# A change to a kernel

A Trainium2 kernel in raw Bass. Each change is traced through the code before it is run; then its result is given, and at the end why.

## The inputs

From the reference program:

~~~python
kernel_name = 'mk_gnn_ffn_d1_gnn_r8_321a0a'
~~~

The reference program's inputs, by name, type and shape:

~~~text
x: float32 [6250, 512]
src: int32 [106250]
dst: int32 [106250]
L0_gnn_W_self: float32 [512, 512]
L0_gnn_b_self: float32 [512]
L0_gnn_W_neigh: float32 [512, 512]
L0_gnn_gamma: float32 [512]
L0_gnn_beta: float32 [512]
L0_gnn_alpha: float32 []
L0_ffn_gate_weight: float32 [16, 512]
L0_ffn_w1: float32 [16, 256, 512]
L0_ffn_w2: float32 [16, 512, 256]
~~~

## The kernel

This version passes the check below. Parts that the changes do not touch are left out, as marked.

~~~python
import concourse.bass as bass
from concourse import mybir
from contextlib import ExitStack
P = 128
N, D, EXPERTS, FF = 6250, 512, 16, 256
EDGES = 106250
CHUNKS = D // P
TILES = -(-N // P)
TAIL = N - (TILES - 1) * P
# ... lines 10 to 22 stand in the diff
DUMMY = EXPERTS * CAP
SCALE = 1024.0
# ... lines 25 to 31 stand in the diff
    return CREDIT - ring + i + 1
def masks(q, n):
    return HALF * q + n
class Count:
    def __init__(self, eng, sem, start):
        self.eng, self.sem, self.start, self.n = eng, sem, start, 0
    def link(self, ins):
        ins.then_inc(self.sem, 1)
        self.n += 1
        self.eng.wait_ge(self.sem, self.start + self.n)
class Part:
    def __init__(self, q, par, n=HALF, rows=P):
        self.q, self.par, self.n, self.rows = q, par, n, rows
    def tile(self, b):
        return HALF * self.q + b
def build(nc, x, src, dst, w_self, b_self, w_neigh, gamma, beta, alpha, gate_t, w1_t, w2_t, out):
    f32, f16, bf16, i32 = mybir.dt.float32, mybir.dt.float16, mybir.dt.bfloat16, mybir.dt.int32
    ALU = mybir.AluOpType
    ACT = mybir.ActivationFunctionType
    X = mybir.AxisListType.X
    ds = bass.ds
    ctx = ExitStack()
    with ctx:
        def sem(name):
            return ctx.enter_context(nc.semaphore(name))
        def sems(name, n):
            return [sem(f"{name}{i}") for i in range(n)]
        def sb(name, shape, dt=f32):
            return ctx.enter_context(nc.sbuf_tensor(name, shape, dt))
        table = nc.dram_tensor("table", [N, 2 * D], f16).ap()
        self_d = nc.dram_tensor("self_d", [TILES * P, D], f32).ap()
        bucket = nc.dram_tensor("bucket", [DUMMY + P, 2 * D], f16).ap()
        w1_parts = nc.dram_tensor("w1_parts", [EXPERTS * P, CHUNKS * 2 * FF], f16).ap()
# ... lines 65 to 72 left out
        ident = sb("ident", [P, P])
        identh = sb("identh", [P, P], f16)
        identb = sb("identb", [P, P], bf16)
        ones = sb("ones", [P, P])
        before = sb("before", [P, EXPERTS + 1])
        before16 = sb("before16", [P, P], bf16)
        ones16 = sb("ones16", [P, P], bf16)
# ... lines 80 to 86 stand in the diff
        nmr = sb("nmr", [P, TILES])
        inv = sb("inv", [P, TILES])
        first = sb("first", [P, TILES, EXPERTS], bf16)
        second = sb("second", [P, TILES, EXPERTS], bf16)
        top = sb("top", [P, 2, TILES])
        stats = sb("stats", [P, UNROLL, 6])
        mv = sb("mv", [P, 2 * UNROLL, 2])
# ... lines 94 to 101 left out
        WORK = 18320
        work = sb("work", [P, WORK])
        place = [0]
        def cut(words, start=None):
            if start is not None:
                place[0] = start
            a = place[0]
            place[0] += words
            assert place[0] <= WORK, place[0]
            return work[:, a:a + words]
# ... lines 112 to 142 stand in the diff
        wst = cut((2 * D + EXPERTS) * CHUNKS, RAW_AT)
# ... lines 144 to 150 stand in the diff
        stage = cut(CHUNKS * FF).rearrange("p (c n) -> p c n", c=CHUNKS)
        staged = cut(CHUNKS * FF).bitcast(f16).rearrange("p (c a n) -> p c a n", c=CHUNKS, a=2)
        assert place[0] <= RAW_AT + (2 * D + EXPERTS) * CHUNKS
        D_AT = WORK - 11130
        scaled = cut(2 * D, D_AT).rearrange("p (b n) -> p b n", b=2)
        aggt = cut(2 * D).bitcast(f16).rearrange("p (b a c n) -> p b a c n", b=2, a=2, c=CHUNKS)
        sbuf = cut(2 * D).rearrange("p (b n) -> p b n", b=2)
# ... lines 158 to 167 left out
        row = cut(4 * HALF).bitcast(i32).rearrange("p (h k b) -> p h k b", h=2, k=2)
# ... lines 169 to 194 left out
        after = old[:, STACKED:STACKED + 4 * 448].bitcast(f32)
# ... lines 196 to 200 left out
        mean, y16 = spare[:, 0:FF], spare[:, FF:FF + D]
        ps = ctx.enter_context(nc.psum_tensor("ps", [P, 8, 512], f32))
        def bank16(b, dt=f16):
            return ps[:, b, :].bitcast(dt)
# ... lines 205 to 217 stand in the diff
        d_stat, d_hn, d_gm, d_bt, d_pr, d_lk, d_x1 = [sem(f"d_{n}") for n in ("stat", "hn", "gm", "bt", "pr", "lk", "x1")]
        d_x2, d_x2l, d_t2, d_xt = [sem(f"d_{n}") for n in ("x2", "x2l", "t2", "xt")]
        d_lg, d_mask, d_pos, d_row = [sem(f"d_{n}") for n in ("lg", "mask", "pos", "row")]
        d_sc1, d_sc2 = sems("d_sc1", HALF), sems("d_sc2", HALF)
        e_w1 = sem("e_w1")
        e_cnt, e_n, e_base, e_reach, e_list, e_done, e_fill = [sem(f"e_{n}") for n in
                                                               ("cnt", "n", "base", "reach", "list", "done", "fill")]
        f_x = sems("f_x", RING)
        f_t, f_xt, f_mm, f_hid, f_hot, f_acc, f_end = [sem(f"f_{n}") for n in
                                                      ("t", "xt", "mm", "hid", "hot", "acc", "end")]
        g_w2 = sems("g_w2", 4)
        g_mean, g_tr, g_trs, g_diag, g_y, g_ys, g_rep, g_yst = [sem(f"g_{n}") for n in
                                                               ("mean", "tr", "trs", "diag", "y", "ys", "rep", "yst")]
        g_ex, g_exd, g_soft, g_mixw, g_rt, g_rts, g_o, g_x, g_out = [sem(f"g_{n}") for n in
                                                                     ("ex", "exd", "soft", "mixw", "rt", "rts", "o", "x", "out")]
        v_link, r_link, k_link, p_link, q_link = sem("v_link"), sem("r_link"), sem("k_link"), sem("p_link"), sem("q_link")
# ... lines 234 to 250 left out
        def beside(eng, body):
            with eng.Fori(0, EXPERTS) as it:
                body(it, P, "max")
            with eng.Fori(EXPERTS, 2 * EXPERTS) as it:
                body(it, P, "split")
            with eng.Fori(2 * EXPERTS, TILES - 1) as it:
                body(it, P, None)
# ... lines 258 to 280 stand in the diff
                sp.dma_start(xin[0:rows, b, :], x[ds(i * P, rows), :]).then_inc(a_x[b], 16)
            def store_table(it, b, rows):
                i = UNROLL * it + b
                sp.wait_ge(a_lo, ready(i))
                sp.dma_start(table[ds(i * P, rows), :], tb[0:rows, b, :]).then_inc(a_st[b], 16)
            for b in range(UNROLL):
# ... lines 287 to 291 left out
            for b, (to, what) in enumerate(first_use):
                sp.dma_start(to, what).then_inc(a_st[b], 16)
            sp.dma_start(wn[:, :, :], w_neigh.rearrange("(c p) n -> p c n", p=P)).then_inc(v_st, 16)
            sp.dma_start(ws[:, 0:2, :], w_self[0:2 * P, :].rearrange("(c p) n -> p c n", p=P)).then_inc(c_ss, 16)
            sp.dma_start(ws[:, 2:4, :], w_self[2 * P:, :].rearrange("(c p) n -> p c n", p=P)).then_inc(c_rs, 16)
            with sp.Fori(0, ROUNDS - 1) as it:
                for b in range(UNROLL):
                    load_x(it + 1, b, P)
                    store_table(it, b, P)
            load_x(ROUNDS, 0, TAIL)
            for b in range(UNROLL):
                store_table(ROUNDS - 1, b, P)
# ... lines 304 to 331 stand in the diff
            def load_w1(lo, hi):
                for e in range(lo, hi):
                    sp.dma_start(w1[:, e, :, :, :].rearrange("p c a n -> p (c a n)"), w1_parts[e * P:(e + 1) * P, :]).then_inc(e_w1, 16)
            def load_d(nxt, cur, prev):
                if nxt:
                    for b in range(nxt.n):
                        i = nxt.tile(b)
                        sp.wait_ge(d_h, reuse(i, 2))
                        sp.dma_start(sbuf[0:nxt.rows, b % 2, :], self_d[ds(i * P, nxt.rows), :]).then_inc(d_s[b % 2], 16)
# ... lines 341 to 363 left out
            for e in range(EXPERTS):
                at = sp.value_load(fillrow[0:1, e:e + 1], min_val=e * CAP, max_val=e * CAP + N)
# ... lines 366 to 368 left out
            with sp.Fori(0, SLOTS // RING) as it:
                for b in range(RING):
                    k = RING * it + b
                    at = sp.value_load(rowk[0:1, ds(k, 1)], min_val=0, max_val=DUMMY)
                    sp.wait_ge(f_t, k + 1)
                    sp.dma_start(xf[:, b, :], bucket[ds(at, P), :]).then_inc(f_x[b], 16)
            sp.wait_ge(f_mm, SLOTS + RING)
            for e in range(EXPERTS):
                sp.dma_start(w2[:, e, :, :], w2_t[e, :, :].rearrange("(c p) n -> p c n", p=P)).then_inc(g_w2[e // 4], 16)
            def store_out(it, n, rows):
                for b in range(n):
                    i = UNROLL * it + b
                    sp.wait_ge(g_x, ready(i))
                    sp.dma_start(out[ds(i * P, rows), :], agg[0:rows, ds(i, 1), 0:D]).then_inc(g_out, 16)
            rounds(sp, store_out)
            sp.wait_ge(g_out, 16 * TILES)
        @block.gpsimd
# ... lines 386 to 397 stand in the diff
            pool.memset(top[:, :, :], 0.0)
            pool.memset(first[:, :, :], 0.0)
            pool.memset(second[:, :, :], 0.0)
            pool.memset(mv[:, :, :], 1.0)
            pool.iota(pick[:, :], pattern=[[-1, EXPERTS]], base=EXPERTS, channel_multiplier=0, **loose)
            pool.iota(ecap[:, :], pattern=[[CAP, EXPERTS]], base=0, channel_multiplier=0, **loose)
            pool.iota(steps49[:, :], pattern=[[P, TILES]], base=0, channel_multiplier=0, **loose)
            ln.link(pool.affine_select(out=ident[:, :], in_=ones[:, :], compare_op=ALU.is_equal, fill=0.0, base=0,
                                       pattern=[[-1, P]], channel_multiplier=1))
            pool.tensor_copy(identh[:, :], ident[:, :])
            pool.tensor_copy(identb[:, :], ident[:, :])
            pool.affine_select(out=before[:, :], in_=ones[:, 0:EXPERTS + 1], compare_op=ALU.is_gt, fill=0.0, base=0,
                               pattern=[[1, EXPERTS + 1]], channel_multiplier=-1)
            pool.affine_select(out=before16[:, :], in_=ones16[:, :], compare_op=ALU.is_gt, fill=0.0, base=0,
                               pattern=[[1, P]], channel_multiplier=-1)
            pool.affine_select(out=shift[:, :], in_=ones[0:EXPERTS, 0:EXPERTS + 1], compare_op=ALU.is_equal, fill=0.0,
                               base=-1, pattern=[[1, EXPERTS + 1]], channel_multiplier=-1).then_inc(s_const, 1)
            pool.memset(zero[:, :], 0.0)
            pool.memset(agg[:, DIRTY:TILES, :], 0.0).then_inc(s_zero, 1)
            for s in (a_lo, d_gm, d_bt, d_x2l):
                pool.sem_inc(s, CREDIT)
            def low(it, n, rows):
                for b in range(n):
                    i = UNROLL * it + b
                    pool.wait_ge(a_norm, ready(i))
                    pool.tensor_tensor(tb[0:rows, b, D:2 * D], xs[0:rows, b % HALF, :], tb[0:rows, b, 0:D],
                                       ALU.subtract).then_inc(a_lo, 1)
            rounds(pool, low)
# ... lines 426 to 437 stand in the diff
                               zero[n * share:(n + 1) * share, :].bitcast(f16)).then_inc(done, 16)
            def route(nxt, cur, prev):
                if nxt:
                    r = slice(0, nxt.rows)
                    for b in range(nxt.n):
                        i = nxt.tile(b)
                        slot = agg[r, ds(i, 1), 0:D]
                        pool.wait_ge(d_hn, ready(i))
                        pool.nop(nofuse=True)
                        pool.tensor_tensor(slot, slot, gammab[r, :].unsqueeze(1), ALU.mult).then_inc(d_gm, 1)
                    for b in range(nxt.n):
                        i = nxt.tile(b)
                        slot = agg[r, ds(i, 1), 0:D]
                        pool.wait_ge(d_gm, ready(i))
                        pool.nop(nofuse=True)
                        pool.tensor_tensor(slot, slot, betab[r, :].unsqueeze(1), ALU.add).then_inc(d_bt, 1)
                if prev:
                    pool.wait_ge(d_row, prev.q + 1)
                    pool.nop(nofuse=True)
                    for b in range(prev.n):
                        for k, done in ((0, d_sc1), (1, d_sc2)):
                            pool.indirect_dma_start(
                                out=bucket[:, :], in_=x2[0:prev.rows, b, :], in_offset=None,
                                out_offset=bass.IndirectOffsetOnAxis(ap=row[0:prev.rows, prev.par, k, b:b + 1], axis=0),
# ... lines 462 to 471 left out
            for k, pickd in enumerate((first, second)):
                last = pool.tensor_tensor(mixw[:, k, :, :], pickd[:, :, :], wide(k), ALU.mult)
# ... lines 474 to 477 left out
        def _(act):
            for s in (a_norm, d_sc, d_hi, d_hn, d_pr, d_x2, d_xt, g_rts):
                act.sem_inc(s, CREDIT)
            act.sem_inc(c_xt, 1)
            act.sem_inc(f_hid, RING)
            def norm(it, n, rows):
                for part in halves(it, n, rows):
                    act.wait_ge(a_stat, part.q + 1)
                    for m in range(part.n):
# ... lines 487 to 490 left out
                        act.activation(xs[0:rows, m, :], xin[0:rows, b, :], ACT.Identity,
                                       bias=gb[0:rows, 0, b:b + 1], scale=gs[0:rows, 0, b:b + 1])
                        act.wait_ge(a_st[b], 16 * (it + 1))
                        act.activation(tb[0:rows, b, 0:D], xin[0:rows, b, :], ACT.Identity,
# ... lines 495 to 517 stand in the diff
                def scale(b):
                    i, r = nxt.tile(b), slice(0, nxt.rows)
                    act.wait_ge(d_t, reuse(i, 2))
                    act.nop(nofuse=True)
                    act.activation(scaled[r, b % 2, :].unsqueeze(1), agg[r, ds(i, 1), 0:D], ACT.Copy,
                                   scale=inv[r, ds(i, 1)]).then_inc(d_sc, 1)
                def high(b):
                    i = nxt.tile(b)
                    act.wait_ge(d_t, ready(i))
# ... lines 527 to 529 left out
                def leaky(b):
                    i, r = cur.tile(b), slice(0, cur.rows)
                    slot = agg[r, ds(i, 1), 0:D]
# ... lines 533 to 551 left out
                if nxt:
                    act.wait_ge(d_stat, nxt.q + 1)
                    act.nop(nofuse=True)
                    for b in range(nxt.n):
                        i, r, c = nxt.tile(b), slice(0, nxt.rows), b
                        slot = agg[r, ds(i, 1), 0:D]
                        act.activation(slot, slot, ACT.Identity, bias=gb[r, nxt.par, c:c + 1],
                                       scale=gs[r, nxt.par, c:c + 1]).then_inc(d_hn, 1)
                if cur:
# ... lines 561 to 564 left out
                    def norm2(b):
# ... lines 566 to 570 left out
                        slot = agg[r, ds(i, 1), 0:D]
# ... lines 572 to 589 left out
            with act.Fori(0, SLOTS // RING) as it:
                for b in range(RING):
                    k = RING * it + b
                    act.wait_ge(f_mm, RING + k + 1)
                    act.wait_ge(f_acc, k + 1)
                    act.activation(hid[:, b, :], ps[:, 3 + b, 0:FF], ACT.Silu, scale=wscale[:, 7:8]).then_inc(f_hid, 1)
            act.wait_ge(g_tr, 1)
            act.copy(es2[:, 0:2 * EXPERTS], ps[:, 7, 0:2 * EXPERTS]).then_inc(g_trs, 1)
            def mix(it, n, rows):
                for b in range(n):
                    i = UNROLL * it + b
                    act.wait_ge(g_rt, ready(i))
                    act.wait_ge(g_o, reuse(i, 2))
                    act.copy(mixt[:, b % 2, 0:rows], ps[:, 1 + b % 2, 0:rows]).then_inc(g_rts, 1)
            rounds(act, mix)
        @block.tensor
# ... lines 606 to 612 stand in the diff
            pe.sem_inc(f_t, RING)
            pe.sem_inc(f_acc, RING)
# ... lines 615 to 636 stand in the diff
                pe.wait_ge(w_diag, turns)
                pe.matmul(ps[:, 6, 256:256 + 2 * n], ones[0:n, :], wpow[0:n, 4:4 + 2 * n], start=True, stop=True).then_inc(w_bc, 1)
            powers(3, wmax[:, 0:3], 1)
            pe.wait_ge(b_done, 1)
            def split_mm(to, left, right, n):
                last = None
                for c in range(n):
                    for a, w in ((0, 0), (0, 1), (1, 0)):
                        last = pe.matmul(to, left(a, c), right(w, c), start=c == 0 and a == 0 and w == 0,
                                         stop=c == n - 1 and a == 1)
# ... lines 647 to 662 stand in the diff
                for k in range(2 * CHUNKS):
                    last = pe.transpose(bank16(4)[:, k * P:k * P + rows], cxp[0:rows, k * P:(k + 1) * P], identh[0:rows, 0:rows])
                last.then_inc(c_t, 1)
            def side_project(i, rows):
                pe.wait_ge(c_xt, i + 2)
# ... lines 668 to 679 stand in the diff
                body(it, P, "max")
            powers(1, wmax[:, 2:3], 2)
            with pe.Fori(EXPERTS, TILES - 1) as it:
                body(it, P, None)
# ... lines 684 to 689 stand in the diff
                    i, r = nxt.tile(b), nxt.rows
                    pe.wait_ge(d_sc, ready(i))
                    pe.wait_ge(d_lo, reuse(i, 2))
                    for c in range(CHUNKS):
                        last = pe.transpose(ps[:, b % 2, c * P:c * P + r], scaled[0:r, b % 2, c * P:(c + 1) * P],
                                            ident[0:r, 0:r])
                    last.then_inc(d_t, 1)
                def project(b):
                    i, r = nxt.tile(b), nxt.rows
                    pe.wait_ge(d_lo, ready(i))
# ... lines 700 to 702 left out
                def turn_x2(b):
# ... lines 704 to 706 left out
                    for k in range(2 * CHUNKS):
                        last = pe.transpose(bank16(4 + b % 2)[:, k * P:k * P + r], x2[0:r, b, k * P:(k + 1) * P],
                                            identh[0:r, 0:r])
                    last.then_inc(d_t2, 1)
                def gate(b):
                    i, r = cur.tile(b), cur.rows
                    pe.wait_ge(d_xt, ready(i))
                    at = (cur.par * HALF + b) * EXPERTS
# ... lines 715 to 747 left out
            def turn(it, b):
# ... lines 749 to 781 left out
            for c in range(FF // P):
                last = pe.transpose(ps[:, 7, c * EXPERTS:(c + 1) * EXPERTS], mean[0:EXPERTS, c * P:(c + 1) * P],
# ... lines 784 to 786 left out
            for e in range(EXPERTS):
                if e % 4 == 0:
                    pe.wait_ge(g_w2[e // 4], 16 * 4)
                for c in range(FF // P):
                    last = pe.matmul(ps[0:EXPERTS, 0, :], diag[:, c, e, :], w2[:, e, c, :],
# ... lines 792 to 815 left out
        def _(dve):
            for s in (d_lo, d_h, d_lk, d_x1, g_x):
                dve.sem_inc(s, CREDIT)
            dve.sem_inc(c_sum, 2)
            dve.sem_inc(c_s, 1)
            dve.sem_inc(v_max, 1)
            dve.sem_inc(v_lo, 1)
# ... lines 823 to 857 stand in the diff
            MAGIC = 0x5f3759df
            CHAIN = 12
            def rstd_chain(ln, cols):
                v, g, f = var[:, 0:cols], guess[:, 0:cols], fix[:, 0:cols]
                ln.link(dve.tensor_scalar(f.bitcast(i32), v.bitcast(i32), 1, None, ALU.logical_shift_right))
                ln.link(dve.tensor_scalar(g.bitcast(i32), f.bitcast(i32), -1.0, float(MAGIC), ALU.mult, ALU.add))
                for _ in range(3):
# ... lines 865 to 868 left out
            def norm_a(it, n, rows):
                for part in halves(it, n, rows):
                    ln = Count(dve, v_link, count + part.q * A_LINKS)
                    r, c0 = slice(0, rows), part.par * HALF
                    for m in range(part.n):
                        b = c0 + m
                        dve.wait_ge(a_x[b], 16 * (it + 1))
                        last = dve.bn_stats(stats[r, m, :], xin[r, b, :])
                    ln.link(last)
                    dve.nop(nofuse=True)
                    for m in range(part.n):
                        last = dve.bn_aggr(mv[r, m, :], stats[r, m, :])
# ... lines 881 to 883 left out
                    at = ds(part.q * HALF, part.n)
# ... lines 885 to 910 left out
            for b in range(UNROLL):
                dve.wait_ge(a_st[b], 16)
# ... lines 913 to 915 left out
            dve.tensor_reduce(wmax[:, 2:3], flat(gw[:, :, :]), X, ALU.max, apply_absolute_value=True).then_inc(w_max, 1)
# ... lines 917 to 919 left out
            for k, (raw, parts) in enumerate(((ws, wsp), (wn, wnp), (gw, gwp))):
                last = dve.scalar_tensor_tensor(parts[:, 1, :, :], raw[:, :, :], wscale[:, k:k + 1], parts[:, 0, :, :],
                                                ALU.mult, ALU.subtract)
            last.then_inc(w_lo, 1)
            count += ln.n
# ... lines 925 to 967 stand in the diff
            dve.wait_ge(v_max, EXPERTS + 1)
            dve.tensor_reduce(wmax[:, 2:3], wmax[:, 3:3 + EXPERTS], X, ALU.max).then_inc(w_max, 1)
            powers(ln, 1, 3, 2)
            count += ln.n
            with dve.Fori(EXPERTS, 2 * EXPERTS) as it:
                body(it, P, "split")
            with dve.Fori(2 * EXPERTS, TILES - 1) as it:
                body(it, P, None)
# ... lines 976 to 981 stand in the diff
            ln = Count(dve, v_link, count)
            ln.link(dve.memset(run[:, 0, :], 0.0))
            ln.link(dve.tensor_scalar(inv[:, :], agg[:, :, D], 1.0, None, ALU.max))
# ... lines 985 to 987 left out
            def dense(nxt, cur, prev):
                def low(b):
                    i, r = nxt.tile(b), nxt.rows
                    dve.wait_ge(d_hi, ready(i))
# ... lines 992 to 1005 left out
                def add_residual(b):
                    i, r = cur.tile(b), slice(0, cur.rows)
                    slot = agg[r, ds(i, 1), 0:D]
# ... lines 1009 to 1018 left out
                for b in range(HALF):
# ... lines 1020 to 1025 left out
                    if cur and b < cur.n:
                        last = stats_x1(b)
                    if nxt and 0 < b <= nxt.n - 1:
                        last = stats_h(b - 1)
                if nxt:
                    add_self(nxt.n - 1)
                    last = stats_h(nxt.n - 1)
                if nxt or cur:
# ... lines 1034 to 1038 left out
                    for on, at in ((nxt, 0), (cur, HALF)):
                        if on:
                            for b in range(on.n):
                                last = dve.bn_aggr(mv[0:on.rows, UNROLL + at + b, :], stats[0:on.rows, at + b, :])
# ... lines 1043 to 1205 left out
~~~

## The check

Each version is built for the chip and then run in the instruction-level simulator with its race detector on. The run must end, and the outputs must be finite and agree with the reference within bounds. A version can fail by a data race, a semaphore race, a deadlock, NaN or inf, wrong values, a read of memory that it has not written, or a refusal by the build. The simulator fills memory that was never written with NaN and refuses most reads of bytes that still belong to an earlier tile.

## Change 1, to the kernel above

~~~diff
--- before.py
+++ after.py
@@ -10,13 +10,16 @@
 HALF = 4
 UNROLL = 2 * HALF
 ROUNDS = (TILES - 1) // UNROLL
-EDGE_TILES = -(-EDGES // P)
-EDGE_CHUNKS = -(-EDGE_TILES // P)
-STEPS = EDGE_TILES + TILES
-SHALF = 8
-GRING = 16
-BODY = 2 * SHALF
+GT = 4
+GE_EDGES = GT * P
+GROUPS = -(-EDGES // GE_EDGES)
+GROUP_CHUNKS = -(-GROUPS // P)
+STEPS = GROUPS + TILES
+GRING = 4
+BODY = 4
 STEP_ROUNDS = STEPS // BODY
+STEP_REST = STEPS - BODY * STEP_ROUNDS
+HOTS = BODY
 SLOTS = -(-2 * N // P) + EXPERTS
 RING = 3
 CAP = (TILES + 1) * P
@@ -25,7 +28,7 @@
 TOP = 2.0 ** 13
 EPS = 1e-5
 CREDIT = UNROLL
-assert STEPS % BODY == 0 and TILES == UNROLL * ROUNDS + 1 and SLOTS % RING == 0
+assert STEP_REST <= 2 and STEP_ROUNDS > TILES and TILES == UNROLL * ROUNDS + 1 and SLOTS % RING == 0
 def ready(i):
     return CREDIT + i + 1
 def reuse(i, ring):
@@ -80,7 +83,7 @@
         onesh = sb("onesh", [P, 1], f16)
         shift = sb("shift", [EXPERTS, EXPERTS + 1])
         iota_row = sb("iota_row", [P, P])
-        iota_p = sb("iota_p", [P, EDGE_CHUNKS])
+        iota_p = sb("iota_p", [P, GROUP_CHUNKS])
         pick = sb("pick", [P, EXPERTS])
         ecap = sb("ecap", [P, EXPERTS])
         rstd1 = sb("rstd1", [P, TILES])
@@ -112,31 +115,33 @@
         xin = cut(UNROLL * D, 0).rearrange("p (b n) -> p b n", b=UNROLL)
         xs = cut(HALF * D).rearrange("p (b n) -> p b n", b=HALF)
         tb = cut(UNROLL * D).bitcast(f16).rearrange("p (b n) -> p b n", b=UNROLL)
-        KW = STEPS + BODY
-        idx_all = cut(KW, WORK - 3 * KW).bitcast(i32)
-        dstrel = cut(KW)
-        jrow = cut(KW).bitcast(i32)
+        TABLES = GROUPS * GT + (STEPS + 2) * GT + 3 * STEPS + GROUP_CHUNKS * P
+        idx_all = cut(GROUPS * GT, WORK - TABLES).bitcast(i32)
+        dstrel = cut((STEPS + 2) * GT)
+        jrow, slotrow, readyrow = (cut(STEPS).bitcast(i32) for _ in range(3))
+        finrow = cut(GROUP_CHUNKS * P).bitcast(i32)
         scratch = agg[:, :, :].rearrange("p t n -> p (t n)")
         b_at = [0]
         def cut_b(words):
             b_at[0] += words
             return scratch[:, b_at[0] - words:b_at[0]]
-        srci = cut_b(EDGE_CHUNKS * P).bitcast(i32).rearrange("p (c e) -> p c e", c=EDGE_CHUNKS)
-        dsti = cut_b(EDGE_CHUNKS * P).bitcast(i32).rearrange("p (c e) -> p c e", c=EDGE_CHUNKS)
-        srcf = cut_b(EDGE_CHUNKS * P).rearrange("p (c e) -> p c e", c=EDGE_CHUNKS)
-        dstf = cut_b(EDGE_CHUNKS * P).rearrange("p (c e) -> p c e", c=EDGE_CHUNKS)
-        most = cut_b(EDGE_CHUNKS)
+        srci, dsti = (cut_b(GROUP_CHUNKS * GE_EDGES).bitcast(i32).rearrange("p (c e) -> p c e", c=GROUP_CHUNKS) for _ in range(2))
+        srcf, dstf = (cut_b(GROUP_CHUNKS * GE_EDGES).rearrange("p (c e) -> p c e", c=GROUP_CHUNKS) for _ in range(2))
+        most = cut_b(GROUP_CHUNKS)
         bounds = cut_b(TILES - 1)
-        passed = cut_b(EDGE_CHUNKS * (TILES - 1)).rearrange("p (c j) -> p c j", c=EDGE_CHUNKS)
+        passed = cut_b(GROUP_CHUNKS * (TILES - 1)).rearrange("p (c j) -> p c j", c=GROUP_CHUNKS)
         turn = cut_b(1)
         kvals = cut_b(STEPS)
         later = cut_b(STEPS)
         jall = cut_b(STEPS)
         tall = cut_b(STEPS)
-        hit = cut_b(2 * STEPS).rearrange("p (a k) -> p a k", a=2)
+        tint = cut_b(STEPS).bitcast(i32)
+        hit = cut_b(GROUP_CHUNKS * STEPS).rearrange("p (c k) -> p c k", c=GROUP_CHUNKS)
+        upto = cut_b(GROUP_CHUNKS * STEPS).rearrange("p (c k) -> p c k", c=GROUP_CHUNKS)
+        fin = cut_b(GROUP_CHUNKS)
         DIRTY = -(-b_at[0] // (D + 1))
-        gath = cut(GRING * D, 0).bitcast(f16).rearrange("p (b n) -> p b n", b=GRING)
-        hot = cut(BODY * P // 2).bitcast(f16).rearrange("p (h b n) -> p h b n", h=2, b=SHALF)
+        gath = cut(GRING * GT * D, 0).bitcast(f16).rearrange("p (g w n) -> p g w n", g=GRING, w=GT)
+        hot = cut(HOTS * GT * P // 2).bitcast(f16).rearrange("p (h w n) -> p h w n", h=HOTS, w=GT)
         cxp = cut(D).bitcast(f16)
         RAW_AT = UNROLL * D + HALF * D + UNROLL * D
         assert place[0] <= RAW_AT
@@ -144,7 +149,7 @@
         ws, wn, gw = (wst[:, a * CHUNKS:b * CHUNKS].rearrange("p (c n) -> p c n", c=CHUNKS)
                       for a, b in ((0, D), (D, 2 * D), (2 * D, 2 * D + EXPERTS)))
         bself = cut(D)
-        assert place[0] <= WORK - 3 * KW
+        assert place[0] <= WORK - TABLES
         place[0] = RAW_AT
         cxt = cut(D).bitcast(f16).rearrange("p (a c n) -> p a c n", a=2, c=CHUNKS)
         cs = cut(D)
@@ -205,13 +210,13 @@
         s_const, s_zero, s_edge, s_pad = sem("s_const"), sem("s_zero"), sem("s_edge"), sem("s_pad")
         a_x, a_st = sems("a_x", UNROLL), sems("a_st", UNROLL)
         a_stat, a_norm, a_lo = sem("a_stat"), sem("a_norm"), sem("a_lo")
-        b_cmp, b_cnt, b_later, b_jb, b_hit, b_acc, b_done = [sem(f"b_{n}") for n in
-                                                             ("cmp", "cnt", "later", "jb", "hit", "acc", "done")]
+        b_cmp, b_cnt, b_later, b_jb, b_hit, b_fin, b_idx, b_rel, b_row, b_done = [
+            sem(f"b_{n}") for n in ("cmp", "cnt", "later", "jb", "hit", "fin", "idx", "rel", "row", "done")]
         w_max, w_tr, w_diag, w_bc, w_scale, w_hi, w_lo = [sem(f"w_{n}") for n in
                                                           ("max", "tr", "diag", "bc", "scale", "hi", "lo")]
         v_ld, v_max, v_hi, v_lo, v_st = [sem(f"v_{n}") for n in ("ld", "max", "hi", "lo", "st")]
-        c_g = sems("c_g", GRING)
-        c_step, c_sum, c_hot = sem("c_step"), sem("c_sum"), sem("c_hot")
+        c_g = sems("c_g", GRING * GT)
+        c_step, c_sum, c_hot, c_ready, c_free = [sem(f"c_{n}") for n in ("step", "sum", "hot", "ready", "free")]
         c_xp, c_t, c_xt, c_mm, c_s, c_rs, c_ss = [sem(f"c_{n}") for n in ("xp", "t", "xt", "mm", "s", "rs", "ss")]
         d_s, d_r = sems("d_s", 2), sems("d_r", 2)
         d_inv, d_sc, d_t, d_hi, d_lo, d_mm, d_h = [sem(f"d_{n}") for n in ("inv", "sc", "t", "hi", "lo", "mm", "h")]
@@ -258,23 +263,26 @@
             body(TILES - 1, TAIL, None)
             with eng.Fori(TILES, STEP_ROUNDS) as it:
                 body(it, 0, None)
+            body(STEP_ROUNDS, 0, None, STEP_REST)
         def chunks16(a, rows):
             return a.rearrange("p (a c n) -> p a c n", a=2, c=CHUNKS)[:, :, :, 0:rows]
         block = ctx.enter_context(nc.Block())
         @block.sync
         def _(sp):
-            full = (EDGE_CHUNKS - 1) * P * P
-            rows_left = (EDGES - full) // P
-            rest = EDGES - full - rows_left * P
+            early = (GROUP_CHUNKS - 1) * P * GE_EDGES
+            whole = (EDGES - early) // GE_EDGES
+            half = whole - whole % 16
+            rest = EDGES - early - whole * GE_EDGES
             for a, t in ((src, srci), (dst, dsti)):
-                sp.dma_start(t[:, 0:EDGE_CHUNKS - 1, :],
-                             a[0:full].rearrange("(c p e) -> p c e", p=P, e=P)).then_inc(s_edge, 16)
+                sp.dma_start(t[:, 0:GROUP_CHUNKS - 1, :],
+                             a[0:early].rearrange("(c p e) -> p c e", p=P, e=GE_EDGES)).then_inc(s_edge, 16)
             sp.wait_ge(s_pad, 2)
             for a, t in ((src, srci), (dst, dsti)):
-                sp.dma_start(t[0:rows_left, EDGE_CHUNKS - 1, :],
-                             a[full:full + rows_left * P].rearrange("(p e) -> p e", e=P)).then_inc(s_edge, 16)
-                sp.dma_start(t[rows_left:rows_left + 1, EDGE_CHUNKS - 1, 0:rest],
-                             a[full + rows_left * P:EDGES].rearrange("(p e) -> p e", p=1)).then_inc(s_edge, 16)
+                for lo, hi in ((0, half), (half, whole)):
+                    sp.dma_start(t[lo:hi, GROUP_CHUNKS - 1, :],
+                                 a[early + lo * GE_EDGES:early + hi * GE_EDGES].rearrange("(p e) -> p e", e=GE_EDGES)).then_inc(s_edge, 16)
+                sp.dma_start(t[whole:whole + 1, GROUP_CHUNKS - 1, 0:rest],
+                             a[early + whole * GE_EDGES:EDGES].rearrange("(p e) -> p e", p=1)).then_inc(s_edge, 16)
             def load_x(it, b, rows):
                 i = UNROLL * it + b
                 sp.wait_ge(a_norm, reuse(i, UNROLL))
@@ -304,28 +312,19 @@
             store_table(ROUNDS, 0, TAIL)
             for b in range(UNROLL):
                 sp.wait_ge(a_st[b], 16 * (1 + ROUNDS + (b == 0)))
-            sp.wait_ge(w_lo, 1)
-            def side(it, rows, w1_turn):
-                if w1_turn == "max":
-                    sp.wait_ge(v_max, it + 1)
-                    sp.dma_start(stage[:, :, :], w1_t[:, ds(it * FF, FF)].rearrange("(c p) n -> p c n", p=P)).then_inc(v_ld, 16)
-                elif w1_turn == "split":
-                    sp.wait_ge(v_max, EXPERTS + 1)
-                    sp.wait_ge(v_lo, it - EXPERTS + 1)
-                    sp.dma_start(stage[:, :, :], w1_t[:, ds((it - EXPERTS) * FF, FF)].rearrange("(c p) n -> p c n", p=P)
-                                 ).then_inc(v_ld, 16)
-                if not rows:
-                    return
-                i = it
-                sp.wait_ge(c_t, i + 1)
-                sp.dma_start(cxp[0:rows, :], table[ds(i * P, rows), :]).then_inc(c_xp, 16)
-                if w1_turn == "split":
-                    sp.wait_ge(v_lo, it - EXPERTS + 2)
-                    sp.dma_start(w1_parts[ds((it - EXPERTS) * P, P), :], staged[:, :, :, :].rearrange("p c a n -> p (c a n)")
-                                 ).then_inc(v_st, 16)
-                sp.wait_ge(c_s, i + 2)
-                sp.dma_start(self_d[ds(i * P, rows), :], cs[0:rows, :]).then_inc(c_ss, 16)
-            beside(sp, side)
+            def arrived(g):
+                for w in range(GT):
+                    sp.wait_ge(c_g[g % GRING * GT + w], 16 * (g // GRING + 1))
+                sp.sem_inc(c_ready, 1)
+            sp.wait_ge(b_row, 1)
+            for g in range(GRING - 1):
+                arrived(g)
+            for g in range(GROUPS - GRING + 1):
+                if g < GROUPS - GRING:
+                    at = sp.value_load(finrow[0:1, g:g + 1], min_val=HOTS + 1, max_val=HOTS + STEPS)
+                    sp.wait_ge(c_step, at)
+                    sp.sem_inc(c_free, 1)
+                arrived(g + GRING - 1)
             sp.wait_ge(c_ss, 16 * (TILES + 1))
             sp.wait_ge(v_st, 16 * (EXPERTS + 1))
             sp.wait_ge(d_inv, 1)
@@ -386,12 +385,12 @@
         def _(pool):
             ln = Count(pool, p_link, 0)
             loose = dict(allow_small_or_imprecise_dtypes=True)
-            pool.memset(srci[:, EDGE_CHUNKS - 1, :], 0).then_inc(s_pad, 1)
-            pool.memset(dsti[:, EDGE_CHUNKS - 1, :], -1).then_inc(s_pad, 1)
+            pool.memset(srci[:, GROUP_CHUNKS - 1, :], 0).then_inc(s_pad, 1)
+            pool.memset(dsti[:, GROUP_CHUNKS - 1, :], -1).then_inc(s_pad, 1)
             pool.memset(ones[:, :], 1.0)
             ln.link(pool.memset(ones16[:, :], 1.0))
             pool.iota(iota_row[:, :], pattern=[[1, P]], base=0, channel_multiplier=0, **loose)
-            pool.iota(iota_p[:, :], pattern=[[P, EDGE_CHUNKS]], base=0, channel_multiplier=1, **loose)
+            pool.iota(iota_p[:, :], pattern=[[P, GROUP_CHUNKS]], base=0, channel_multiplier=1, **loose)
             pool.iota(bounds[:, :], pattern=[[P, TILES - 1]], base=P, channel_multiplier=0, **loose)
             pool.iota(kvals[:, :], pattern=[[1, STEPS]], base=0, channel_multiplier=0, **loose).then_inc(s_const, 1)
             pool.memset(onesh[:, :], 1.0)
@@ -426,12 +425,14 @@
             for b in range(UNROLL):
                 pool.wait_ge(a_st[b], 16 * (1 + ROUNDS + (b == 0)))
             pool.wait_ge(b_done, 1)
-            for k in range(STEPS):
-                if k >= GRING:
-                    pool.wait_ge(c_step, BODY + k - GRING + 1)
-                pool.indirect_dma_start(
-                    out=gath[:, k % GRING, :], out_offset=None, in_=table[:, :],
-                    in_offset=bass.IndirectOffsetOnAxis(ap=idx_all[:, k:k + 1], axis=0)).then_inc(c_g[k % GRING], 16)
+            for g in range(GROUPS):
+                if g >= GRING:
+                    pool.wait_ge(c_free, g - GRING + 1)
+                for w in range(GT):
+                    t = GT * g + w
+                    pool.indirect_dma_start(
+                        out=gath[:, g % GRING, w, :], out_offset=None, in_=table[:, :],
+                        in_offset=bass.IndirectOffsetOnAxis(ap=idx_all[:, t:t + 1], axis=0)).then_inc(c_g[g % GRING * GT + w], 16)
             share = P // (2 * HALF)
             for n, done in enumerate(d_sc1 + d_sc2):
                 pool.dma_start(bucket[DUMMY + n * share:DUMMY + (n + 1) * share, :],
@@ -495,23 +496,41 @@
                                        bias=gb[0:rows, 0, b:b + 1], scale=gs[0:rows, 0, b:b + 1]).then_inc(a_norm, 1)
             rounds(act, norm)
             act.wait_ge(b_done, 1)
-            def side(it, rows, w1_turn):
+            def side(it, rows, w1_turn, n=BODY):
+                if w1_turn == "max":
+                    act.wait_ge(v_max, it + 1)
+                    act.dma_start(stage[:, :, :], w1_t[:, ds(it * FF, FF)].rearrange("(c p) n -> p c n", p=P)).then_inc(v_ld, 16)
+                elif w1_turn == "split":
+                    act.wait_ge(v_max, EXPERTS + 1)
+                    act.wait_ge(v_lo, it - EXPERTS + 1)
+                    act.dma_start(stage[:, :, :], w1_t[:, ds((it - EXPERTS) * FF, FF)].rearrange("(c p) n -> p c n", p=P)
+                                  ).then_inc(v_ld, 16)
+                if not rows:
+                    return
+                i = it
+                act.wait_ge(c_t, i + 1)
+                act.dma_start(cxp[0:rows, :], table[ds(i * P, rows), :]).then_inc(c_xp, 16)
                 if w1_turn == "split":
                     act.wait_ge(w_scale, 2)
                     act.wait_ge(v_ld, 16 * (it + 1))
                     act.wait_ge(v_st, 16 * (it - EXPERTS + 1))
                     act.activation(staged[:, :, 0, :], stage[:, :, :], ACT.Copy, scale=wscale[:, 3:4]).then_inc(v_hi, 1)
-                if not rows:
-                    return
-                i = it
                 act.wait_ge(c_t, i + 2)
                 act.wait_ge(c_mm, i + 1)
                 act.copy(cxt[:, :, :, 0:rows], chunks16(bank16(4), rows)).then_inc(c_xt, 1)
+                if w1_turn == "split":
+                    act.wait_ge(v_lo, it - EXPERTS + 2)
+                    act.dma_start(w1_parts[ds((it - EXPERTS) * P, P), :], staged[:, :, :, :].rearrange("p c a n -> p (c a n)")
+                                  ).then_inc(v_st, 16)
+                act.wait_ge(c_s, i + 2)
+                act.dma_start(self_d[ds(i * P, rows), :], cs[0:rows, :]).then_inc(c_ss, 16)
             act.wait_ge(w_scale, 1)
             act.activation(wsp[:, 0, :, :], ws[:, :, :], ACT.Copy, scale=wscale[:, 0:1])
             act.activation(wnp[:, 0, :, :], wn[:, :, :], ACT.Copy, scale=wscale[:, 1:2])
             act.activation(gwp[:, 0, :, :], gw[:, :, :], ACT.Copy, scale=wscale[:, 2:3]).then_inc(w_hi, 1)
             act.wait_ge(w_lo, 1)
+            for b in range(UNROLL):
+                act.wait_ge(a_st[b], 16 * (1 + ROUNDS + (b == 0)))
             beside(act, side)
             act.wait_ge(d_inv, 1)
             def dense(nxt, cur, prev):
@@ -606,7 +625,7 @@
         def _(pe):
             for s in (d_t, d_mm, d_t2, d_lg, g_rt, g_o):
                 pe.sem_inc(s, CREDIT)
-            pe.sem_inc(c_step, BODY)
+            pe.sem_inc(c_step, HOTS)
             pe.sem_inc(c_t, 1)
             pe.sem_inc(c_mm, 1)
             pe.sem_inc(f_mm, RING)
@@ -615,22 +634,26 @@
             NJ = TILES - 1
             pe.wait_ge(s_const, 2)
             pe.wait_ge(b_cmp, 1)
-            for c in range(EDGE_CHUNKS):
+            for c in range(GROUP_CHUNKS):
                 last = pe.matmul(ps[0:NJ, 6, 0:1], passed[:, c, :], ones[:, 0:1], start=c == 0,
-                                 stop=c == EDGE_CHUNKS - 1)
+                                 stop=c == GROUP_CHUNKS - 1)
             last.then_inc(b_cnt, 1)
+            for c in range(GROUP_CHUNKS):
+                for w in range(GT):
+                    last = pe.transpose(ps[:, c, w * P:(w + 1) * P], srcf[:, c, w * P:(w + 1) * P], ident[:, :])
+            last.then_inc(b_idx, 1)
             pe.wait_ge(b_later, 1)
-            H = STEPS // 2
-            for h in range(2):
-                last = pe.matmul(ps[:, h, 0:H], ones[0:NJ, :], later[0:NJ, h * H:(h + 1) * H], start=True, stop=True)
-            last.then_inc(b_jb, 1)
-            for c in range(EDGE_CHUNKS):
-                pe.wait_ge(b_hit, c + 1)
-                for t, bank in ((srcf, 2), (dstf, 4)):
-                    for h in range(2):
-                        last = pe.matmul(ps[:, bank + h, 0:H], t[:, c, :], hit[:, c % 2, h * H:(h + 1) * H],
-                                         start=c == 0, stop=c == EDGE_CHUNKS - 1)
-                last.then_inc(b_acc, 1)
+            pe.matmul(ps[:, 7, 0:STEPS], ones[0:NJ, :], later[0:NJ, :], start=True, stop=True).then_inc(b_jb, 1)
+            pe.wait_ge(b_hit, 1)
+            for w in range(GT):
+                for c in range(GROUP_CHUNKS):
+                    last = pe.matmul(ps[:, 2 + w, 0:STEPS], dstf[:, c, w * P:(w + 1) * P], hit[:, c, :],
+                                     start=c == 0, stop=c == GROUP_CHUNKS - 1)
+            last.then_inc(b_rel, 1)
+            pe.wait_ge(b_fin, 1)
+            for c in range(GROUP_CHUNKS):
+                last = pe.matmul(ps[0:1, 6, c * P:(c + 1) * P], fin[:, c:c + 1], ident[:, :], start=True, stop=True)
+            last.then_inc(b_row, 1)
             def powers(n, cols, turns):
                 pe.wait_ge(w_max, turns)
                 pe.transpose(ps[0:n, 6, 0:P], cols, ident[:, :]).then_inc(w_tr, 1)
@@ -647,16 +670,20 @@
                 return last
             def step(it, s):
                 k = BODY * it + s
-                b, h = s % SHALF, s // SHALF
                 r = 2 * (s % 2)
-                if b == 0:
-                    pe.wait_ge(c_hot, 2 * it + h + 1)
-                pe.wait_ge(c_g[s], 16 * (it + 1))
+                at = pe.value_load(slotrow[0:1, ds(k, 1)], min_val=0, max_val=GRING - 1)
+                here = pe.value_load(readyrow[0:1, ds(k, 1)], min_val=1, max_val=GROUPS)
+                pe.wait_ge(c_hot, k + 1)
                 pe.wait_ge(c_sum, k + 1)
-                oh = hot[:, h, b, :]
-                pe.matmul(ps[:, r, :], oh, gath[:, s, 0:D], start=True, stop=False)
-                pe.matmul(ps[:, r, :], oh, gath[:, s, D:2 * D], start=False, stop=True)
-                pe.matmul(ps[:, r + 1, 0:1], oh, onesh[:, :], start=True, stop=True).then_inc(c_step, 1)
+                pe.wait_ge(c_ready, here)
+                for w in range(GT):
+                    oh = hot[:, s, w, :]
+                    for half in range(2):
+                        pe.matmul(ps[:, r, :].unsqueeze(1), oh, gath[:, ds(at, 1), w, half * D:(half + 1) * D],
+                                  start=w == 0 and half == 0, stop=w == GT - 1 and half == 1)
+                for w in range(GT):
+                    last = pe.matmul(ps[:, r + 1, 0:1], hot[:, s, w, :], onesh[:, :], start=w == 0, stop=w == GT - 1)
+                last.then_inc(c_step, 1)
             def side_turn(i, rows):
                 pe.wait_ge(c_xp, 16 * (i + 1))
                 pe.wait_ge(c_xt, i + 1)
@@ -668,12 +695,12 @@
                 pe.wait_ge(c_s, i + 1)
                 split_mm(ps[0:rows, 5, :], lambda a, c: cxt[:, a, c, 0:rows], lambda w, c: wsp[:, w, c, :],
                          CHUNKS).then_inc(c_mm, 1)
-            def body(it, rows, w1_turn):
-                for s in range(BODY):
+            def body(it, rows, w1_turn, n=BODY):
+                for s in range(n):
                     step(it, s)
-                    if rows and s == 5:
+                    if rows and s == 1:
                         side_turn(it, rows)
-                    if rows and s == 10:
+                    if rows and s == 2:
                         side_project(it, rows)
             pe.wait_ge(w_lo, 1)
             with pe.Fori(0, EXPERTS) as it:
@@ -684,6 +711,7 @@
             body(TILES - 1, TAIL, None)
             with pe.Fori(TILES, STEP_ROUNDS) as it:
                 body(it, 0, None)
+            body(STEP_ROUNDS, 0, None, STEP_REST)
             pe.wait_ge(d_inv, 1)
             def dense(nxt, cur, prev):
                 def turn_agg(b):
@@ -823,35 +851,45 @@
             dve.sem_inc(f_xt, RING)
             ln = Count(dve, v_link, 0)
             NJ = TILES - 1
-            dve.wait_ge(s_edge, 16 * 6)
+            dve.wait_ge(s_edge, 16 * 8)
             dve.tensor_copy(srcf[:, :, :], srci[:, :, :])
             ln.link(dve.tensor_copy(dstf[:, :, :], dsti[:, :, :]))
             ln.link(dve.tensor_reduce(most[:, :], dstf[:, :, :], X, ALU.max))
             dve.wait_ge(s_const, 1)
-            ln.link(dve.tensor_scalar(turn[:, :], iota_p[:, EDGE_CHUNKS - 1:EDGE_CHUNKS], float(EDGE_TILES), 1e6,
-                                      ALU.is_ge, ALU.mult))
-            ln.link(dve.tensor_tensor(most[:, EDGE_CHUNKS - 1:EDGE_CHUNKS], most[:, EDGE_CHUNKS - 1:EDGE_CHUNKS],
-                                      turn[:, :], ALU.add))
-            dve.tensor_tensor(passed[:, :, :], bounds[:, :].unsqueeze(1).to_broadcast([P, EDGE_CHUNKS, NJ]),
-                              most[:, :].unsqueeze(2).to_broadcast([P, EDGE_CHUNKS, NJ]), ALU.is_gt).then_inc(b_cmp, 1)
+            LASTC = slice(GROUP_CHUNKS - 1, GROUP_CHUNKS)
+            ln.link(dve.tensor_scalar(turn[:, :], iota_p[:, LASTC], float(GROUPS), 1e6, ALU.is_ge, ALU.mult))
+            ln.link(dve.tensor_tensor(most[:, LASTC], most[:, LASTC], turn[:, :], ALU.add))
+            dve.tensor_tensor(passed[:, :, :], bounds[:, :].unsqueeze(1).to_broadcast([P, GROUP_CHUNKS, NJ]),
+                              most[:, :].unsqueeze(2).to_broadcast([P, GROUP_CHUNKS, NJ]), ALU.is_gt).then_inc(b_cmp, 1)
             dve.wait_ge(b_cnt, 1)
             ln.link(dve.tensor_tensor(turn[0:NJ, :], ps[0:NJ, 6, 0:1], iota_p[0:NJ, 0:1], ALU.add))
             dve.tensor_scalar(later[0:NJ, :], kvals[0:NJ, :], turn[0:NJ, :], None, ALU.is_gt).then_inc(b_later, 1)
+            dve.wait_ge(b_idx, 1)
+            for c in range(GROUP_CHUNKS):
+                n = min(P, GROUPS - c * P)
+                dve.tensor_copy(idx_all[:, c * GE_EDGES:c * GE_EDGES + n * GT].rearrange("p (g w) -> p w g", w=GT),
+                                ps[:, c, :].rearrange("p (w g) -> p w g", w=GT)[:, :, 0:n])
             dve.wait_ge(b_jb, 1)
-            H = STEPS // 2
-            jsplit = jall[:, :].rearrange("p (h k) -> p h k", h=2)
-            ln.link(dve.tensor_copy(jsplit, ps[:, 0:2, 0:H]))
-            dve.tensor_copy(jrow[0:1, 0:STEPS], jall[0:1, :])
+            ln.link(dve.tensor_copy(jall[:, :], ps[:, 7, 0:STEPS]))
+            dve.tensor_copy(jrow[0:1, :], jall[0:1, :])
             ln.link(dve.tensor_tensor(tall[:, :], kvals[:, :], jall[:, :], ALU.subtract))
-            for c in range(EDGE_CHUNKS):
-                if c >= 2:
-                    dve.wait_ge(b_acc, c - 1)
-                dve.tensor_scalar(hit[:, c % 2, :], tall[:, :], iota_p[:, c:c + 1], None, ALU.is_equal).then_inc(b_hit, 1)
-            dve.wait_ge(b_acc, EDGE_CHUNKS)
-            dve.memset(dstrel[:, STEPS:KW], 0.0)
-            dve.tensor_copy(idx_all[:, 0:STEPS].rearrange("p (h k) -> p h k", h=2), ps[:, 2:4, 0:H])
-            ln.link(dve.scalar_tensor_tensor(dstrel[:, 0:STEPS].rearrange("p (h k) -> p h k", h=2), jsplit, -float(P),
-                                             ps[:, 4:6, 0:H], ALU.mult, ALU.add))
+            for c in range(GROUP_CHUNKS):
+                last = dve.tensor_scalar(hit[:, c, :], tall[:, :], iota_p[:, c:c + 1], None, ALU.is_equal)
+            last.then_inc(b_hit, 1)
+            for c in range(GROUP_CHUNKS):
+                last = dve.tensor_scalar(upto[:, c, :], tall[:, :], iota_p[:, c:c + 1], None, ALU.is_le)
+            ln.link(last)
+            dve.tensor_reduce(fin[:, :], upto[:, :, :], X, ALU.add).then_inc(b_fin, 1)
+            ln.link(dve.tensor_copy(tint[0:1, :], tall[0:1, :]))
+            dve.tensor_scalar(slotrow[0:1, :], tint[0:1, :], GRING - 1, None, ALU.bitwise_and)
+            dve.tensor_scalar(readyrow[0:1, :], tall[0:1, :], float(GROUPS - 1), 1.0, ALU.min, ALU.add)
+            dve.memset(dstrel[:, STEPS * GT:(STEPS + 2) * GT], 0.0)
+            dve.wait_ge(b_rel, 1)
+            ln.link(dve.scalar_tensor_tensor(dstrel[:, 0:STEPS * GT].rearrange("p (k w) -> p w k", w=GT),
+                                             jall[:, :].unsqueeze(1).to_broadcast([P, GT, STEPS]), -float(P),
+                                             ps[:, 2:2 + GT, 0:STEPS], ALU.mult, ALU.add))
+            dve.wait_ge(b_row, 1)
+            ln.link(dve.tensor_scalar(finrow[0:1, :], ps[0:1, 6, 0:GROUP_CHUNKS * P], float(HOTS), None, ALU.add))
             dve.memset(agg[:, 0:DIRTY, :], 0.0).then_inc(b_done, 1)
             count = ln.n
             dve.wait_ge(s_const, 2)
@@ -925,43 +963,43 @@
             dve.wait_ge(s_zero, 1)
             for b in range(UNROLL):
                 dve.wait_ge(a_st[b], 16 * (1 + ROUNDS + (b == 0)))
-            def one_hots(q, h):
-                dve.wait_ge(c_step, SHALF * q + SHALF)
-                dve.tensor_tensor(hot[:, h, :, :], iota_row[:, :].unsqueeze(1).to_broadcast([P, SHALF, P]),
-                                  dstrel[:, ds(SHALF * q, SHALF)].unsqueeze(2).to_broadcast([P, SHALF, P]),
+            def one_hots(k, slot):
+                dve.wait_ge(c_step, k + 1)
+                dve.tensor_tensor(hot[:, slot, :, :], iota_row[:, :].unsqueeze(1).to_broadcast([P, GT, P]),
+                                  dstrel[:, ds(GT * k, GT)].unsqueeze(2).to_broadcast([P, GT, P]),
                                   ALU.is_equal).then_inc(c_hot, 1)
             def add_step(it, s):
                 k = BODY * it + s
                 j = dve.value_load(jrow[0:1, ds(k, 1)], min_val=0, max_val=TILES - 1)
-                dve.wait_ge(c_step, BODY + k + 1)
+                dve.wait_ge(c_step, HOTS + k + 1)
                 dve.wait_ge(c_sum, 2 + k)
                 r = 2 * (s % 2)
                 dve.tensor_tensor(agg[:, ds(j, 1), :], agg[:, ds(j, 1), :],
                                   ps[:, r:r + 2, :].rearrange("p a n -> p (a n)")[:, 0:D + 1].unsqueeze(1),
                                   ALU.add).then_inc(c_sum, 1)
             def side(it, rows, w1_turn, s):
-                if w1_turn == "max" and s == 6:
+                if w1_turn == "max" and s == 2:
                     dve.wait_ge(v_ld, 16 * (it + 1))
                     dve.tensor_reduce(wmax[:, ds(it + 3, 1)], flat(stage[:, :, :]), X, ALU.max,
                                       apply_absolute_value=True).then_inc(v_max, 1)
-                if w1_turn == "split" and s == 6:
+                if w1_turn == "split" and s == 2:
                     dve.wait_ge(v_hi, it - EXPERTS + 1)
                     dve.scalar_tensor_tensor(staged[:, :, 1, :], stage[:, :, :], wscale[:, 3:4], staged[:, :, 0, :],
                                              ALU.mult, ALU.subtract).then_inc(v_lo, 1)
                 i = it
-                if rows and s == 13:
+                if rows and s == 3:
                     dve.wait_ge(c_mm, i + 2)
                     dve.wait_ge(c_ss, 16 * (i + 1))
                     dve.scalar_tensor_tensor(cs[0:rows, :], ps[0:rows, 5, :], wscale[0:rows, 4:5], bself[0:rows, :],
                                              ALU.mult, ALU.add).then_inc(c_s, 1)
-            def body(it, rows, w1_turn):
-                one_hots(2 * it + 1, 1)
-                for s in range(BODY):
+            def body(it, rows, w1_turn, n=BODY):
+                for s in range(n):
+                    if n == BODY:
+                        one_hots(BODY * it + s + 2, (s + 2) % HOTS)
                     add_step(it, s)
-                    if s == SHALF - 1:
-                        one_hots(2 * it + 2, 0)
                     side(it, rows, w1_turn, s)
             one_hots(0, 0)
+            one_hots(1, 1)
             with dve.Fori(0, EXPERTS) as it:
                 body(it, P, "max")
             ln = Count(dve, v_link, count)
@@ -976,6 +1014,7 @@
             body(TILES - 1, TAIL, None)
             with dve.Fori(TILES, STEP_ROUNDS) as it:
                 body(it, 0, None)
+            body(STEP_ROUNDS, 0, None, STEP_REST)
             dve.wait_ge(c_sum, 2 + STEPS)
             dve.wait_ge(c_ss, 16 * (TILES + 1))
             dve.wait_ge(v_st, 16 * (EXPERTS + 1))
~~~

### Trace

1. Hunks in order.
- Constants: GT=4, GE_EDGES=512, GROUPS=208, GROUP_CHUNKS=2, STEPS=208+49=257, GRING=4, BODY=4, STEP_ROUNDS=64, STEP_REST=1, HOTS=4.
- Buffers: `idx_all`, `dstrel`, `jrow`, `slotrow`, `readyrow`, `finrow`, the `cut_b` scratch over `agg`, `gath`, `hot`.
- - Semaphores: `b_acc` gives way to `b_fin`, `b_idx`, `b_rel` and `b_row`; 16 `c_g`, new `c_ready` and `c_free`.
- `beside` gains a remainder. Edge loads become 8 DMAs.
- SP side work is replaced by `arrived` and `c_free`; the DMAs move to ACT.
- Pool gathers four tiles per group.
- PE index build, `step` and body change, over banks 0 to 7.
- DVE table build, `one_hots` and body change.

2. Do constants and space hold? The assert sees 1 <= 2, 64 > 49 and 49 = 8*6+1. TABLES = 832+1036+771+256 = 2895 words, so it starts at 15425. `gath` takes 0..8192, `hot` 1024 words to 9216, `cxp` 512 to 9728, under RAW_AT = 10240. Raw weights end at 14400 and `bself` at 14912, below 15425. The scratch is 4096+2+48+96+1+5*257+514+514+2 = 6558 words, so DIRTY = 13. The final `memset(agg[:, 0:DIRTY, :])` covers all of it.

3. Do the edges land whole? `early` = 65536, `whole` = 40714//512 = 79, `half` = 64, `rest` = 266. Rows 0..63, 64..78, then row 79 columns 0..265 are loaded. That is 2+6 = 8 DMAs, and DVE waits for 16*8. Only the full total is waited on. Padding of chunk 1 is ordered by `s_pad`; the first DMAs touch chunk 0 only. Rows 80..127 and the end of row 79 hold 0 and -1.

4. Is the step map right? `turn[j]` = groups wholly below bound j, plus j, and is strictly increasing. So j(k) rises by at most one per step and t = k-j never falls. Tile 0 runs through the first group not wholly below its bound, and tile 1 restarts on that same group. At k=256, j=48 and t=208. Group 208 is chunk 1 row 80, dst -1, giving a negative relative index, so no column matches. `readyrow` clamps to min(208,207)+1 = 208 and the slot is 208&3 = 0, holding finite group 204 that nothing rewrites.

5. Are the index layouts consistent? The transpose gives ps[e, c, w*128+g] = srcf[g, c, w*128+e]. The copy places it at column 4g+w, with n=128 then 80, ending at 512+320 = 832. Pool reads t = 4g+w. `dstrel` is written as "(k w)" and read at `ds(GT * k, GT)`. Both match. The `bitwise_and` runs int32 to int32 on `tint`, which was linked first; its integer immediate is a raw pattern, as the Trainium skill's bit-vector mode states.

6. PSUM during the build. Counts use bank 6, indices banks 0-1, j bank 7, dst banks 2-5, fin bank 6 again. DVE reads bank 6 before `b_later`; PE rewrites it only after `b_fin`, which follows on DVE. The fin matmul runs in bank 6 while DVE may read banks 2-5, so there is no shared bank. In banks 2-5 each accumulation over c finishes before the next bank's group starts. The transposes use `ident` after `s_const` 2. The later `powers` write waits for `w_max`, raised after DVE read `finrow` from bank 6. No collision arises, and each PSUM read follows its semaphore (`b_cnt`, `b_idx`, `b_jb`, `b_rel`, `b_row`).

7. Can that build lock? DVE raises `b_hit` and `b_fin` before waiting `b_rel`; PE raises `b_rel`, then waits `b_fin`, then raises `b_row`. No cycle.

8. Is `finrow` read too early? SP waits only `b_row`, which PE raises before DVE writes `finrow`. That looks unsafe. Yet SP first runs `arrived(0)` to `arrived(2)`, waiting on `c_g`. Those are raised by gathers issued after `pool.wait_ge(b_done, 1)`, and DVE raises `b_done` after `ln.link` on `finrow`. The read is ordered through that chain. PE's reads of `slotrow` and `readyrow` come after its own `b_done` wait.

9. The ring. `fin[g]` counts steps with t <= g. With credit 4, finishing step L raises `c_step` to 4+L+1, and `finrow` = count+4 is the same number. SP at g=0 frees slot 0, then waits for group 3; pool's g=4 waits `c_free` >= 1. Middle, g=100: free 101, arrive 103. Last: g=203 gives `c_free` 204, which pool's g=207 waits for; g=204 only arrives 207. Finishing group g needs arrivals up to g, all announced one or more iterations earlier. There is no cycle. Each `c_g` has one DMA in flight, since its next user waits for `c_free`, raised after SP saw the previous count.

10. Hot slots. `one_hots(k)` waits `c_step` >= k+1, meaning step k-4 is done, the last reader of slot k%4. DVE writes k+2 before adding k; PE needs `c_hot` >= k+1. At it=63, s=3 it writes k=257, reading `dstrel` columns 1028..1031, inside 1036 and zeroed by the memset. The remainder step 256 uses slot 0, written at s=2 of round 63. Step k waits `c_sum` >= k+1, so its PSUM pair (0,1 or 2,3) was drained at k-2. `c_sum` ends at 2+257, as DVE waits.

11. The accumulation. Bank r takes eight matmuls, the start flag only at w=0 half=0, and bank r+1 four with start at w=0. The Trainium skill has the first matmul clear the bank's bits, so the two banks do not disturb each other. Shapes are [128,1,512] on both sides, with f16 operands.

12. ACT now issues the side DMAs. Max turn: stage, `cxp`, `cxt` copy, then waits `c_s` i+2. PE side_turn after step 1 needs only `c_xp`; project after step 2 needs `c_xt`; DVE at s=2 needs `v_ld`, at s=3 `c_mm`. All are issued before ACT blocks. Split turn: ACT raises `v_hi` and copies `cxt` before `wait_ge(v_lo, it - EXPERTS + 2)`, so neither DVE nor PE is starved. At it=16 ACT waits `v_max` 17 and then `w_scale` 2; PE and DVE run `powers` between their loops without ACT.

13. Moved hazards. `cxp` overlays `tb`, and reads `table`; ACT's added `a_st` waits cover both. `cxt` and `stage` overlay raw weights; `act.wait_ge(w_lo, 1)` precedes. `cs` is rewritten only after `c_ss` 16*(i+1). `staged` is rewritten after `v_st`. SP's later reads of `self_d` and `w1_parts` wait for 16*50 and 16*17, the counts that ACT's stores reach on top of the first 16 from SP's weight loads.

14. Phase D overlays the tables from word 7190. Its printed first writers on SP and ACT wait for `d_inv`, which follows `c_sum` 259 and so every PE table read; DVE's memset of `run` follows its own `c_sum` wait. The phase-D buffers and some bodies are left out. The 204 unrolled SP `value_load` calls depend on register reuse in the builder, unseen here, though each value dies at the next wait.

15. Weighing: no printed line yields a fault. The riskiest new access is SP's read of `finrow` behind the weak `b_row` wait, closed by the `c_g` waits in `arrived`, which follow pool's `b_done`. The residue is builder limits on registers and dynamic operands. The forecast is a pass.

Verdict before the run: it passes the check (chance of passing: 85 in 100).

### Result

The version passed the check. It also gave the right result on a Trainium2 chip.

## Why change 1 passed

A near version failed with a data race:

~~~text
RaceCondition: Single-core race (core 0)
WRITE(work) without proper synchronization with prior op READ(work) which is Pool instruction #76, but this WRITE is only synchronized with Pool instructions through #74. The current op is SDMA packets on HWDGE queue of Activation (qActDynamicHW) engines 0,1,2,3,4,5,6,7,8,9,10,11,12,13,14,15 (#1 on engine 0).
Prior Instruction I-4355 :  PL TensorTensor wait:S[a_norm]>=R[Pool_tmp_4352] out=[dt.float16@work_set+18944:[[36640, 128], [1, 512]]] in=[dt.float32@work_set+5120:[[18320, 128], [1, 512]], dt.float16@work_set+18432:[[36640, 128], [1, 512]]] op=AluOpType.subtract  update:S[a_lo]++1
[cut]
~~~

From that version to this one:

~~~diff
--- before.py
+++ after.py
@@ -530,4 +530,6 @@
             act.activation(gwp[:, 0, :, :], gw[:, :, :], ACT.Copy, scale=wscale[:, 2:3]).then_inc(w_hi, 1)
             act.wait_ge(w_lo, 1)
+            for b in range(UNROLL):
+                act.wait_ge(a_st[b], 16 * (1 + ROUNDS + (b == 0)))
             beside(act, side)
             act.wait_ge(d_inv, 1)
~~~

The change moves the side DMAs from SP to ACT. SP had waited for the full count of every `a_st[b]` before its side loop; ACT had waited only for lower counts, in `norm`. ACT's first `cxp` load can write words of `work` that phase A still uses (`stage` lies past word 10240, over the raw weights, which `w_lo` orders): `cut(D)` for `cxp` comes after `gath` and `hot`, at words 9216 to 9727, inside `tb`, which spans 6144 to 10239.

The added lines `for b in range(UNROLL): act.wait_ge(a_st[b], 16 * (1 + ROUNDS + (b == 0)))` keep it right. The first 16 on each `a_st[b]` come from a `first_use` load; every later increment comes from a table store that SP issued after `a_lo`, so the full count proves that Pool's `subtract` has finished reading `xs` and `tb`, and that the stores have finished reading `tb`.

The near version lacks exactly these two lines. Its message names a write by "HWDGE queue of Activation" against a Pool read of `work` by the TensorTensor waiting on `a_norm`, synchronized only through Pool #74 where #76 was needed. That instruction reads `xs` at word 5120 and `tb` at word 9216, which is also the first word of `cxp`. The write is therefore likely the first `cxp` load; the message does not print its address.

The rule is in the code and the message: the queue that issues a DMA needs the order itself.

The trace in hindsight. The forecast was right. Step 13 decided it: "ACT's added `a_st` waits cover both" is the line that the near version lacks, though step 15 ranked SP's `finrow` read as the riskiest access instead. That read is closed, as step 8 showed, through `c_g` and `b_done`.

False: step 12, "All are issued before ACT blocks". ACT waits `c_t` i+1 before the `cxp` load, and `c_t` i+2 and `c_mm` i+1 before the `cxt` copy; what holds is that PE supplies these without needing later ACT work. In the same step, "needs only `c_xp`" leaves out `pe.wait_ge(c_xt, i + 1)` in `side_turn`, which the previous turn's copy (or the initial credit) meets.

The recounted totals stand: 2895 table words from 15425, 6558 scratch words, DIRTY 13. Step 14 rested on left-out lines and on unseen register handling; the pass settles that the build accepts the 204 loads.

To carry over. When DMAs move to another engine's queue, list the waits that the old queue had passed before issuing them, and check that the new engine has equivalent ones for every earlier reader and writer of the overlaid destination and for whatever wrote the source.
